# A change to a kernel

A Trainium2 kernel in raw Bass. Each change is traced through the code before it is run; then its result is given, and at the end why.

## The inputs

From the reference program:

~~~python
kernel_name = 'mk_perceiver_d1_seqx_r8_d2a0ea'
~~~

The reference program's inputs, by name, type and shape:

~~~text
x: float32 [128, 32, 128]
ctx_768: float32 [128, 257, 96]
L0_xattn_Wq: float32 [128, 1024]
L0_xattn_Wk: float32 [96, 1024]
L0_xattn_Wv: float32 [96, 1024]
L0_xattn_Wo: float32 [1024, 128]
L0_xattn_bo: float32 [128]
L0_attn_mix_k: float32 [1, 1, 128]
L0_attn_mix_v: float32 [1, 1, 128]
L0_attn_mix_r: float32 [1, 1, 128]
L0_attn_W_key: float32 [128, 128]
L0_attn_W_value: float32 [128, 128]
L0_attn_W_receptance: float32 [128, 128]
L0_attn_W_output: float32 [128, 128]
L0_attn_time_decay: float32 [16]
L0_attn_time_first: float32 [16]
L0_ffn_Wr: float32 [8, 128]
L0_ffn_br: float32 [8]
L0_ffn_W1: float32 [8, 512, 128]
L0_ffn_b1: float32 [8, 512]
L0_ffn_W2: float32 [8, 128, 512]
L0_ffn_b2: float32 [8, 128]
~~~

## The kernel

This version passes the check below. Parts that the changes do not touch are left out, as marked.

~~~python
from contextlib import ExitStack
import concourse.bass as bass
from concourse import mybir
ALU = mybir.AluOpType
ACT = mybir.ActivationFunctionType
AX = mybir.AxisListType
F32 = mybir.dt.float32
F16 = mybir.dt.float16
I32 = mybir.dt.int32
U32 = mybir.dt.uint32
P = 128
EPS = 1e-5
FMAX = 3.4028234663852886e38
def wait(eng, sem, value):
    if isinstance(value, int) and value <= 0:
        return
    eng.wait_ge(sem, value)
class Chain:
    def __init__(self, eng, sem):
        self.eng, self.sem, self.base, self.count = eng, sem, 0, 0
    def at(self, base):
        self.base, self.count = base, 0
    def link(self, ins):
        self.count += 1
        ins.then_inc(self.sem, 1)
        self.eng.wait_ge(self.sem, self.base + self.count)
    def mark(self, ins):
        self.count += 1
        ins.then_inc(self.sem, 1)
def perceiver_layer_kernel(nc, x, ctx, ctxT, WqT, WkT, WvT, Wo, bo, mixT, W4T, WrT, br, W1T, b1T_d, W2T, b2, out):
    B, N, C = x.shape
    _, M, CC = ctx.shape
    HD = WqT.shape[0]
    H = 16
    D = HD // H
    SCALE = float(D) ** -0.5
    TOK = B * N
    G = TOK // P
    GB = P // N
    QT = H * N // P
# ... lines 41 to 45 left out
    CH = 8
    CT = G // CH
    SEQ = CT * GB
    T = CT * P
    E = WrT.shape[1]
    FF = W1T.shape[2]
# ... lines 52 to 54 left out
    MG = 2
# ... lines 56 to 58 left out
    LR = R3 * QT
# ... lines 60 to 69 left out
    FR = 9
    NBLK = E * CAP + NT - CAP
    NBLK += -NBLK * TR % (2 * FR * P) // TR
# ... lines 73 to 79 stand in the diff
    def sem(name):
        return top.enter_context(nc.semaphore(name))
    with top:
        psum = top.enter_context(nc.psum_tensor("bank", [P, 8, 512], F32))
        bank = [psum[:, i, :] for i in range(8)]
        R = sb("R", [P, G, RW])
        X = R[:, :, 0:C]
        identf = sb("identf", [P, P])
# ... lines 88 to 91 left out
        std = sb("std", [P, G])
        rst = sb("rst", [P, G])
        tmpv = sb("tmpv", [P, G])
        varp = sb("varp", [P, G])
        xn = sb("xn", [P, 2, CT, C])
# ... lines 97 to 105 left out
        GQ = G // NQ
        consts = sb("consts", [P, 3, GQ])
# ... lines 108 to 147 left out
        s_var = sem("s_var")
        s_std = sem("s_std")
# ... lines 150 to 178 left out
        s_ql = sem("s_ql")
        s_S = sem("s_S")
        s_nmax = sem("s_nmax")
        s_exp = sem("s_exp")
# ... lines 183 to 190 left out
        s_Tl = sem("s_Tl")
        s_PV = sem("s_PV")
        s_Oh = sem("s_Oh")
        s_Ol = sem("s_Ol")
# ... lines 195 to 200 left out
        s_m = {n: sem("m_" + n) for n in ("w", "zero", "stat", "mv", "rs", "rs2", "xd", "xn", "xT", "xc", "k", "v", "r", "ek", "er", "er1", "sum",
# ... lines 202 to 204 left out
        s_w3r = [sem(f"s_w3r{h}") for h in range(4)]
        s_w3h = sem("s_w3h")
        s_w3l = sem("s_w3l")
        s_small = sem("s_small")
        s_rw = sem("s_rw")
        s_ftab = sem("s_ftab")
# ... lines 211 to 217 left out
        s_sorted = sem("s_sorted")
        s_route = sem("s_route")
        s_f = {n: sem("f_" + n) for n in ("xn", "xT", "xc", "lg", "rt")}
        s_xs = [sem(f"s_xs{u}") for u in range(4)]
        s_store = [sem(f"s_store{u}") for u in range(4)]
        s_t = {n: sem("t_" + n) for n in ("xn", "xT", "xh", "xl", "h", "hr", "hh", "hl", "y", "yb", "out")}
# ... lines 224 to 265 left out
        x3T = asb("x3T", [P, 2, T])
        wrT = asb("wrT", [P, E])
        brb = asb("brb", [P, E])
        lg = asb("lg", [P, G, E])
# ... lines 270 to 278 left out
        w1r = lsb("w1r", [P, E, FF])
        w2fr = lsb("w2fr", [P, E, FF])
        W1h = lsb("W1h", [P, E, FF], F16)
        W1l = lsb("W1l", [P, E, FF], F16)
        W2h = lsb("W2h", [P, E, FF], F16)
        W2l = lsb("W2l", [P, E, FF], F16)
# ... lines 285 to 333 left out
        def pe_scores(n, par, b, s4, tiles):
            wait(nc.tensor, s_cTh, n + 1)
            wait(nc.tensor, s_cT, n + 1)
            for t in tiles:
                wait(nc.tensor, s_exp, QT * n + 1 if t == 3 else QT * (n - 1) + (t or 3) + 1)
# ... lines 339 to 343 left out
        def pe_q(k, c, tok, b=3, free=None):
            wait(nc.tensor, s_ql, k if free is None else free)
# ... lines 346 to 351 left out
        def pe_pv_high(n, par, s8):
            wait(nc.tensor, s_Ol, n)
# ... lines 354 to 359 left out
        def pe_pv_low(n, par, s8, gp, b, pairs):
            wait(nc.tensor, s_Tl, n + 1)
# ... lines 362 to 364 left out
            if b == 0:
                wait(nc.tensor, s_z[gp], 16 * QT * pairs)
            for t in range(QT):
                last = nc.tensor.matmul(bank[6][0:CC, t * P:(t + 1) * P], Z[:, gp, b, t, :], L12[:, par, :],
                                        start=False, stop=(t == QT - 1))
            last.then_inc(s_PV, 1)
        def pe_y(n, part, par):
            wait(nc.tensor, s_res, n - 5)
            if n_static(n) == 5:
                wait(nc.tensor, s_abl, 8)
            for h in range(part * QT, part * QT + QT):
                for k, (o, w) in enumerate(((Oh, Bhi), (Oh, Blo), (Ol, Bhi))):
                    last = nc.tensor.matmul(bank[7][:, 512 - C:512], o[:, par, h, :], w[:, h, :],
                                            start=(h == part * QT and k == 0), stop=(h == part * QT + QT - 1 and k == 2))
            last.then_inc(s_y, 1)
        def pe_probsT(n, par, c):
            wait(nc.tensor, s_Tl, n)
            for t in range(QT):
                last = nc.tensor.transpose(bank[4 + c][:, t * P:(t + 1) * P], Pn[:, par, t, c * P:(c + 1) * P],
                                           identf[:, :])
            last.then_inc(s_T, 1)
        def n_static(n):
            return n if isinstance(n, int) else None
        def exists(n, last=B):
            return not isinstance(n, int) or 0 <= n < last
        def pe_step(it, j):
            n, g, jj, gp = where(it, j)
            if exists(n + 1):
                if (j + 1) % GB == 0:
                    wait(nc.tensor, s_ql, n + 5)
                pe_scores(n + 1, ((j + 1) // GB) % NP2, (j + 1) % GB, (j + 1) % 4, (0, 1, 2))
# ... lines 396 to 406 stand in the diff
                pe_scores(n + 1, ((j + 1) // GB) % NP2, (j + 1) % GB, (j + 1) % 4, (3,))
            if exists(n - 1):
                pe_pv_low(n - 1, (j - 1) % NP2, (j - 1) % NC8, ((j - 1) // GB) % NP2, (j - 1) % GB,
                          it + 1 + (j - 1) // NC8)
            if exists(n - 5):
# ... lines 412 to 421 stand in the diff
                wait(nc.tensor, s_elo, n + 1)
                wait(nc.tensor, s_L12, n)
                nc.tensor.transpose(bankh[7][:, 0:P], e12p[:, n_par(j), :], ident[:, :]).then_inc(s_left, 1)
            pe_mix(it, j, n)
# ... lines 426 to 431 stand in the diff
        UNIT = {4: 1, 6: 2, 8: 3, 10: 4, 12: 5, 14: 6, 21: 7}
        def pe_early(n):
            n = n_static(n)
            if n is not None and -1 <= n < 3:
                k = n + 1
                wait(nc.tensor, s_ql, n + 6)
                wait(nc.tensor, s_wvo, 32)
                for a in range(4):
                    lo, pair = (k % 2) * D, k // 2 * 4 + a
                    last = nc.tensor.matmul(bank[3][0:CC, a * C:(a + 1) * C], wvT[lo:lo + D, pair, :],
                                            wo_r[lo:lo + D, pair, :], start=True, stop=True)
                last.then_inc(s_ab, 1)
            if n in UNIT:
                wait(nc.tensor, s_ql, n + 6)
                wait(nc.tensor, s_xn1, UNIT[n] + 1)
                pe_norm_T(UNIT[n] % 2, 3, s_x1T)
        def act_early(n):
            n = n_static(n)
            if n is not None and -1 <= n < 3:
                k = n + 1
                wait(nc.scalar, s_ab, 5 + k)
                nc.scalar.activation(heads(Bhi, k), bank[3][0:CC, :].rearrange("p (a c) -> p a c", a=4), ACT.Copy)\
# ... lines 454 to 456 left out
            if n == 5:
                wait(nc.scalar, s_w2, 32)
                nc.scalar.activation(nlw[:, :], dcy, ACT.Exp).then_inc(s_texp, 1)
                wait(nc.scalar, s_m["zero"], 5)
# ... lines 461 to 464 left out
        def act_x1h(u):
            wait(nc.scalar, s_x1T, u + 1)
            nc.scalar.activation(x1h[:, T * u:T * (u + 1)], bank[3][:, :], ACT.Copy).then_inc(s_x1h, 1)
        def dve_x1l(u):
            wait(nc.vector, s_x1h, u + 1)
            nc.vector.tensor_tensor(x1l[:, T * u:T * (u + 1)], bank[3][:, :], x1h[:, T * u:T * (u + 1)],
                                    ALU.subtract).then_inc(s_x1l, 1)
# ... lines 472 to 487 left out
        def dve_early(n):
# ... lines 489 to 505 left out
            if n == 7:
                wait(nc.vector, s_texp, 2)
                nc.vector.reciprocal(iap[:, :], apw[:, :]).then_inc(s_tdve, 1)
# ... lines 509 to 514 left out
        def dve_early_end(n):
            n = n_static(n)
            if n is not None and -1 <= n < 3:
                k = n + 1
                wait(nc.vector, s_abh, 5 + k)
                nc.vector.tensor_tensor(heads(Blo, k), bank[3][0:CC, :].rearrange("p (a c) -> p a c", a=4),
                                        heads(Bhi, k), ALU.subtract).then_inc(s_abl, 1)
            if n in UNIT:
                dve_x1l(UNIT[n])
        def pool_rstd1(q):
# ... lines 525 to 529 left out
            nc.gpsimd.tensor_tensor(vep1, mv1[:, sl, 1], consts[:, 0, :], ALU.add).then_inc(s_ln1, 1)
            wait(nc.gpsimd, s_ln1, r + 1)
            nc.gpsimd.tensor_tensor(r0, vep1, consts[:, 1, :], ALU.pow).then_inc(s_ln1, 1)
            nc.gpsimd.tensor_tensor(hv, vep1, consts[:, 1, :], ALU.mult).then_inc(s_ln1, 1)
# ... lines 534 to 538 left out
            nc.gpsimd.tensor_tensor(cr, hv, consts[:, 2, :], ALU.add).then_inc(s_ln1, 1)
            wait(nc.gpsimd, s_ln1, r + 6)
            nc.gpsimd.tensor_tensor(rst1[:, sl], r0, cr, ALU.mult).then_inc(s_rst1, 1)
        def pool_bo(u):
            wait(nc.gpsimd, s_bob, 16)
            wait(nc.gpsimd, s_xn1, u + 1)
            xc = X[:, CT * u:CT * (u + 1), :]
            nc.gpsimd.tensor_tensor(xc, xc, bob[:, :].unsqueeze(1).broadcast_to([P, CT, C]), ALU.add).then_inc(s_bo, 1)
        def pool_early(n):
            n = n_static(n)
# ... lines 549 to 571 left out
        def pool_tables():
# ... lines 573 to 579 left out
                                    pattern=[[-HS, H], [0, HS]], channel_multiplier=1).then_inc(s_tab, 1)
            nc.gpsimd.wait_ge(s_tab, 4)
            nc.gpsimd.affine_select(out=bv, in_=bv, compare_op=ALU.is_ge, fill=0.0, base=HS - 1,
# ... lines 583 to 598 stand in the diff
                last = nc.tensor.matmul(bank[b][:, P + t * E:P + (t + 1) * E], x3T[:, i % 2, t * P:(t + 1) * P],
                                        wrT[:, :], start=True, stop=True)
            last.then_inc(s_f["rt"], 1)
        def act_unit_norm(i):
            wait(nc.scalar, s_f["xT"], i - 1)
            wait(nc.scalar, s_nmr, 1 + max(0, i - UA + 1))
            for t in range(CT):
                k = CT * i + t
# ... lines 607 to 617 stand in the diff
                                    bank[b][:, P:P + CT * E].rearrange("p (t e) -> p t e", e=E),
                                    brb[:, :].unsqueeze(1).broadcast_to([P, CT, E]), ALU.add)\
                .then_inc(s_f["lg"], 1)
        def pe_mix_free(it, j):
            prev = n_static(it)
            prev = None if prev is None else 8 * it + j - 1
            if prev is not None and -1 <= prev < 3:
                wait(nc.tensor, s_abl, 6 + prev)
            if prev in UNIT:
                wait(nc.tensor, s_x1l, UNIT[prev] + 1)
            if j == 0 and chunk(it, 4) is not None:
                wait(nc.tensor, s_m["res"], it - 3)
            if j == 1 and chunk(it, 2) is not None:
                wait(nc.tensor, s_m["xc"], it - 1)
            if j == 2 and chunk(it, 2) is not None:
                wait(nc.tensor, s_m["ek"], it - 1)
            if j == 3 and chunk(it, 2) is not None:
                wait(nc.tensor, s_m["esum"], it - 1)
            if j == 4 and chunk(it, 2) is not None:
                wait(nc.tensor, s_m["ekv"], it - 1)
            if j == 5 and chunk(it, 2) is not None:
                wait(nc.tensor, s_m["er"], it - 1)
            if j == 6 and chunk(it, 3) is not None:
                wait(nc.tensor, s_m["res"], it - 2)
        def pe_mix_bank(it, j, n):
            if exists(n + 5):
# ... lines 644 to 650 stand in the diff
                c = it - 2
                pe_mix_bank(it, j, n)
                wait(nc.tensor, s_m["xn"], c + 1)
                for t in range(MG):
                    last = nc.tensor.transpose(bank[3][:, t * P:(t + 1) * P], xn2[:, t, :], identf[:, :])
                last.then_inc(s_m["xT"], 1)
            if j == 1 and chunk(it, 2) is not None:
                c = it - 2
                pe_mix_bank(it, j, n)
                wait(nc.tensor, s_m["xc"], c + 1)
                if n_static(it) == 2:
# ... lines 662 to 692 left out
        def act_step(it, j):
            n, g, jj, gp = where(it, j)
            if exists(n - 1):
                wait(nc.scalar, s_PV, n - 2)
                for c in range(MC):
                    wait(nc.scalar, s_T, MC * (n - 1) + c + 1)
                    nc.scalar.activation(Th[:, n_par(j - 1), c, :], bank[4 + c][:, :], ACT.Copy).then_inc(s_Th, 1)
            for t in range(QT):
# ... lines 701 to 705 left out
                if exists(n + 1):
                    if t == 0:
                        wait(nc.scalar, s_elo, n)
                    wait(nc.scalar, s_nmax, (QT - 1) * (n + 1) + max(t, 1))
                    nc.scalar.activation(Pe[:, n_par(j + 1), t, :], bank[SB[t]][:, 0:M], ACT.Exp,
                                         bias=nmax[:, n_par(j + 1), t:t + 1],
# ... lines 712 to 719 stand in the diff
                wait(nc.scalar, s_PV, n)
                nc.scalar.activation(Oh[:, ((j - 1) // GB) % NP2, :, ((j - 1) % GB) * N:((j - 1) % GB + 1) * N],
# ... lines 722 to 731 stand in the diff
        def act_mix(it, j):
            if j == 0 and chunk(it, 2) is not None:
                c = it - 2
                wait(nc.scalar, s_m["k"], c)
                wait(nc.scalar, s_m["xm"], c)
                wait(nc.scalar, s_m["xT"], c + 1)
                nc.scalar.activation(xT33[:, :, 1:N + 1], time(bank[3][:, 0:MT]), ACT.Copy).then_inc(s_m["xc"], 1)
# ... lines 739 to 743 left out
            if j == 2 and chunk(it, 2) is not None:
# ... lines 745 to 748 left out
                nc.scalar.activation(esum[:, :], bank[3][:, 0:MT], ACT.Copy).then_inc(s_m["esum"], 1)
            if j == 4 and chunk(it, 2) is not None:
# ... lines 751 to 756 left out
                nc.scalar.activation(er1[:, :], er[:, :], ACT.Copy, bias=1.0).then_inc(s_m["er1"], 1)
        def q_view(buf, par, c):
            return buf[:, par, :, c * P:(c + 1) * P].rearrange("p b (h t) -> p h b t", h=QT)
        def act_q(k, par, c, b=3):
            wait(nc.scalar, s_q, k + 1)
            wait(nc.scalar, s_S, QT * (k - c) - QT * GB)
            nc.scalar.activation(q_view(qh, par, c), bank[b][0:CC, :].rearrange("p (h b t) -> p h b t", h=QT, b=GB),
                                 ACT.Copy).then_inc(s_qh, 1)
        def dve_q(k, par, c, b=3):
            wait(nc.vector, s_qh, k + 1)
            nc.vector.tensor_tensor(q_view(ql, par, c), bank[b][0:CC, :].rearrange("p (h b t) -> p h b t", h=QT, b=GB),
                                    q_view(qh, par, c), ALU.subtract).then_inc(s_ql, 1)
        def dve_step(it, j):
            n, g, jj, gp = where(it, j)
            if exists(n + 1):
                wait(nc.vector, s_S, QT * (n + 1) + 2)
                nc.vector.tensor_reduce(nmax[:, n_par(j + 1), 0:2], psum[:, 0:2, 0:M], AX.X, ALU.max, negate=True)\
                    .then_inc(s_nmax, 1)
            if exists(n - 1):
                wait(nc.vector, s_Th, MC * n)
                nc.vector.tensor_tensor(Tl[:, n_par(j - 1), :, :], psum[:, 4:4 + MC, :], Th[:, n_par(j - 1), :, :],
                                        ALU.subtract).then_inc(s_Tl, 1)
            for t in (2, 3):
# ... lines 780 to 783 left out
                if exists(n + 1):
                    wait(nc.vector, s_S, QT * (n + 1) + t + 1)
# ... lines 786 to 793 left out
            if exists(n + 1):
                wait(nc.vector, s_exp, QT * (n + 2))
                wait(nc.vector, s_pn, n)
                nc.vector.reciprocal(rsum[:, n_par(j + 1), :], sums[:, n_par(j + 1), :]).then_inc(s_rs, 1)
# ... lines 798 to 800 left out
            if exists(n):
                wait(nc.vector, s_left, n + 1)
                wait(nc.vector, s_PV, n - 1)
# ... lines 804 to 814 stand in the diff
                nc.vector.tensor_tensor(Ol[sl], bank[6][0:CC, :].rearrange("p (h t) -> p h t", h=H), Oh[sl],
# ... lines 816 to 824 stand in the diff
                wait(nc.vector, s_res, GB * (g - 1))
                wait(nc.vector, s_m["mv"], g - 3)
                wait(nc.vector, s_m["xd"], it - 1)
# ... lines 828 to 881 left out
        def dve_mix_c(it, j):
            if j == 1 and chunk(it, 3) is not None:
# ... lines 884 to 886 left out
                nc.vector.reciprocal(rec[:, :], denm[:, :]).then_inc(s_m["rec"], 1)
        def dve_mix_end(it, j):
            if j == 5 and chunk(it, 3) is not None:
                c = it - 3
                wait(nc.vector, s_m["y"], c + 1)
                xc = X[:, bass.ds(MG * c, MG), :]
                nc.vector.tensor_tensor(xc, xc, bank[3][:, 0:MT].rearrange("p (t c) -> p t c", t=MG), ALU.add)\
# ... lines 894 to 901 left out
        def pool_prep(n, s8, par, b):
            wait(nc.gpsimd, s_PV, n - 7)
            nc.gpsimd.tensor_tensor(chi[:, s8, :, :], raw[:, par, b, :, :],
                                    one[:, 0:1].unsqueeze(2).broadcast_to([P, MC, CC]), ALU.mult)\
                .then_inc(s_chi, 1)
            wait(nc.gpsimd, s_chi, n + 1)
            nc.gpsimd.tensor_tensor(clo[:, s8, :, :], raw[:, par, b, :, :], chi[:, s8, :, :], ALU.subtract)\
                .then_inc(s_clo, 1)
        def pool_cT(n, s4, par, b):
            wait(nc.gpsimd, s_cTh, n + 1)
            nc.gpsimd.tensor_tensor(cT[:, s4, 1, 0:M], rawT[:, par, b, :], cT[:, s4, 0, 0:M], ALU.subtract)\
                .then_inc(s_cT, 1)
        def pool_step(it, j):
            n, g, jj, gp = where(it, j)
            if exists(n + 1):
# ... lines 917 to 919 left out
                nc.gpsimd.tensor_tensor(Pn[:, par, :, :], Pe[:, par, :, :],
                                        rsum[:, par, :].unsqueeze(2).broadcast_to([P, QT, M]), ALU.mult)\
# ... lines 922 to 925 left out
                e12 = e12p[:, par, 0:LR].rearrange("p (r t) -> p r t", t=QT)
                nc.gpsimd.tensor_tensor(e12[:, 0:R3:2, :], lastcol.unsqueeze(1).broadcast_to([P, 2, QT]),
                                        one[:, 0:1].unsqueeze(2).broadcast_to([P, 2, QT]), ALU.mult).then_inc(s_ehi, 1)
                wait(nc.gpsimd, s_ehi, n + 2)
                nc.gpsimd.tensor_tensor(e12[:, 1, :], lastcol, e12[:, 0, :], ALU.subtract).then_inc(s_elo, 1)
            if exists(n + 4):
# ... lines 932 to 934 left out
                if (j + 4) % GB == 0:
                    wait(nc.gpsimd, s_ctxT[((j + 4) // GB) % NP2],
                         16 * (it + 1 + ((j + 4) // GB - ((j + 4) // GB) % NP2) // NP2))
# ... lines 938 to 943 stand in the diff
            mix_out(nc.gpsimd, it, j)
            mix_xm(nc.gpsimd, it, j)
            mix_states(nc.gpsimd, it, j)
        def pool_norm2(it, j):
            if j == 5 and chunk(it, 1) is not None:
# ... lines 949 to 952 left out
                nc.gpsimd.tensor_tensor(vep[:, :], mv[:, :, 1], consts[:, 0, 0:MG], ALU.add).then_inc(s_m["rs"], 1)
                wait(nc.gpsimd, s_m["rs"], r + 1)
                nc.gpsimd.tensor_tensor(rs0[:, :], vep[:, :], consts[:, 1, 0:MG], ALU.pow).then_inc(s_m["rs"], 1)
                nc.gpsimd.tensor_tensor(rsv[:, :], vep[:, :], consts[:, 1, 0:MG], ALU.mult).then_inc(s_m["rs"], 1)
# ... lines 957 to 961 left out
                nc.gpsimd.tensor_tensor(rsc[:, :], rsv[:, :], consts[:, 2, 0:MG], ALU.add).then_inc(s_m["rs"], 1)
                wait(nc.gpsimd, s_m["rs"], r + 6)
                wait(nc.gpsimd, s_m["xT"], c)
                nc.gpsimd.tensor_tensor(rst2[:, :], rs0[:, :], rsc[:, :], ALU.mult).then_inc(s_m["rs2"], 1)
            if j == 6 and chunk(it, 1) is not None:
                c = it - 1
                nc.gpsimd.tensor_tensor(xd[:, :, :], X[:, bass.ds(MG * c, MG), :],
                                        mv[:, :, 0:1].broadcast_to([P, MG, C]), ALU.subtract).then_inc(s_m["xd"], 1)
                wait(nc.gpsimd, s_m["rs2"], c + 1)
                wait(nc.gpsimd, s_m["xd"], c + 1)
                nc.gpsimd.tensor_tensor(xn2[:, :, :], xd[:, :, :], rst2[:, :].unsqueeze(2).broadcast_to([P, MG, C]),
                                        ALU.mult).then_inc(s_m["xn"], 1)
        def mix_dx(eng, it, j):
            if j == 0 and chunk(it, 2) is not None:
                c = it - 2
                wait(eng, s_m["xc"], c + 1)
                eng.tensor_tensor(time(dx[:, :]), xT33[:, :, 1:N + 1], xT33[:, :, 0:N], ALU.subtract)\
# ... lines 979 to 986 left out
        def mix_xm(eng, it, j):
            if j == 1 and chunk(it, 2) is not None:
# ... lines 989 to 992 left out
                eng.tensor_tensor(mdx[:, :, :], dx[:, :].unsqueeze(1).broadcast_to([P, 2, MT]),
                                        mix[:, 1:3].unsqueeze(2).broadcast_to([P, 2, MT]), ALU.mult).then_inc(s_m["mdx"], 1)
# ... lines 995 to 998 left out
        def mix_states(eng, it, j):
            if j == 2 and chunk(it, 2) is not None:
                c = it - 2
                wait(eng, s_m["cs"], 4 * c)
                wait(eng, s_m["esum"], c + 1)
                eng.tensor_tensor(time(fab[:, 1, :]), time(esum[:, :]), over_seqs(iap[:, 1:N + 1]), ALU.mult)\
                    .then_inc(s_m["fab"], 1)
            if j == 3 and chunk(it, 2) is not None:
                c = it - 2
                wait(eng, s_m["ekv"], c + 1)
                eng.tensor_tensor(time(fab[:, 0, :]), time(ekv[:, :]), over_seqs(iap[:, 1:N + 1]), ALU.mult)\
                    .then_inc(s_m["fab"], 1)
            if j in (4, 5) and chunk(it, 2) is not None:
                c, k = it - 2, 5 - j
                wait(eng, s_m["sst"], 2 * c)
                wait(eng, s_m["cs"], 4 * c + 2 * (j - 3))
                wait(eng, s_m["st"], 2 * c + j - 4)
                eng.tensor_tensor(time(sraw[:, k, :]), cs[:, k, :, 0:N], over_seqs(apw[:, 0:N]), ALU.mult)\
                    .then_inc(s_m["st"], 1)
        LIT = B // 8
        def pipeline(eng, step):
# ... lines 1020 to 1022 left out
            with eng.Fori(4, LIT - 1) as it:
                for j in range(-1, 7):
                    step(it, j)
            for j in range(-1, 7):
                step(LIT - 1, j)
            for j in range(-1, 5):
                step(LIT, j)
        def drain(step, it, a, b):
            for j in range(a, b):
                step(it, j)
        def time(a):
            return a.rearrange("p (s n) -> p s n", n=N)
        def over_seqs(a):
            return a.unsqueeze(1).broadcast_to([P, MS, N])
# ... lines 1037 to 1048 left out
        ln3 = Chain(nc.vector, s_lnc)
        def dve_var(a, b, part):
            wait(nc.vector, s_m["stat3"], b)
            wait(nc.vector, s_rst1, NQ)
            st = stats[:, a:b, :]
            ln3.mark(nc.vector.tensor_tensor(tmpv[:, a:b], st[:, :, 1], st[:, :, 4], ALU.add))
            ln3.mark(nc.vector.tensor_tensor(std[:, a:b], st[:, :, 1], st[:, :, 4], ALU.subtract))
            ln3.link(nc.vector.tensor_tensor(rst[:, a:b], st[:, :, 2], st[:, :, 5], ALU.add))
            ln3.mark(nc.vector.tensor_scalar(mean[:, a:b], tmpv[:, a:b], 0.5, None, ALU.mult))
            ln3.link(nc.vector.scalar_tensor_tensor(varp[:, a:b], std[:, a:b], 0.25, std[:, a:b], ALU.mult, ALU.mult))
# ... lines 1059 to 1070 stand in the diff
            ln3.link(nc.vector.tensor_tensor(rst[:, a:b], rst[:, a:b], tmpv[:, a:b], ALU.mult))
            nc.vector.scalar_tensor_tensor(nmr[:, a:b], mean[:, a:b], -1.0, rst[:, a:b], ALU.mult, ALU.mult)\
                .then_inc(s_nmr, 1)
            nc.vector.tensor_copy(R[:, a:b, C + 1], mean[:, a:b]).then_inc(s_row, 1)
            nc.vector.tensor_copy(R[:, a:b, C + 2], rst[:, a:b]).then_inc(s_row, 1)
        def dve_norm(i):
            wait(nc.vector, s_f["xT"], i - 1)
            for t in range(CT):
                k = CT * i + t
                last = nc.vector.tensor_scalar(xn[:, i % 2, t, :], X[:, k, :], mean[:, k:k + 1], rst[:, k:k + 1],
                                               ALU.subtract, ALU.mult)
            last.then_inc(s_f["xn"], 1)
        rank = Chain(nc.vector, s_route)
        def dve_hot(a, b):
            wait(nc.vector, s_ftab, 7)
            l, q, w, m = lg[:, a:b, :], eq[:, a:b, :], wt[:, a:b, :], mx[:, a:b]
            wide = [P, b - a, E]
            rank.link(nc.vector.tensor_reduce(m, l, AX.X, ALU.max))
            rank.link(nc.vector.tensor_tensor(q, l, m.unsqueeze(2).broadcast_to(wide), ALU.is_equal))
            rank.link(nc.vector.tensor_tensor(w, q, desc[:, :].unsqueeze(1).broadcast_to(wide), ALU.mult))
            rank.link(nc.vector.tensor_reduce(m, w, AX.X, ALU.max))
            nc.vector.tensor_tensor(hot[:, a:b, :], w, m.unsqueeze(2).broadcast_to(wide), ALU.is_equal).then_inc(s_hot, 1)
        def dve_rank(a, b, half):
            wait(nc.vector, s_hot, half + 1)
            wait(nc.vector, s_cnt, 2 * half + 2)
            rank.link(nc.vector.tensor_copy(cnt[:, a + 1:b + 1, :].rearrange("p g e -> p (g e)"),
# ... lines 1097 to 1104 left out
            wait(nc.vector, s_route, rank.count)
            q = eq[:, a:b, :]
            rank.link(nc.vector.tensor_tensor(q, bank[0][:, 0:(b - a) * E].rearrange("p (g e) -> p g e", e=E),
                                              run[:, a:b, :], ALU.add))
            rank.link(nc.vector.tensor_tensor(q, q, hot[:, a:b, :], ALU.mult))
            rank.link(nc.vector.tensor_reduce(posf[:, a:b], q, AX.X, ALU.add))
            nc.vector.tensor_copy(pos[:, a:b], posf[:, a:b]).then_inc(s_pos, 1)
            if half == 0:
                rank.link(nc.vector.tensor_copy(cnt[:, b, :], run[:, b, :]))
# ... lines 1114 to 1120 left out
        def pe_norm_T(par, b, s):
            for t in range(CT):
                last = nc.tensor.transpose(bank[b][:, t * P:(t + 1) * P], xn[:, par, t, :], identf[:, :])
            last.then_inc(s, 1)
        @block.sync
        def _(sp):
# ... lines 1127 to 1136 left out
            def load_z(g, par):
                wait(sp, s_PV, GB * (g - 1))
                for t in range(QT):
                    sp.dma_start(Z[t:LR:QT, par, :, t, :], zdram[:, bass.ds(GB * g, GB), :]).then_inc(s_z[par], 16)
# ... lines 1141 to 1146 left out
            sp.dma_start(bob[:, :], bo.rearrange("(o c) -> o c", o=1).broadcast_to([P, C])).then_inc(s_bob, 16)
# ... lines 1148 to 1150 left out
            for r, part in enumerate((c256h, c256h, c256l)):
                sp.dma_start(zdram[r], part[:, :]).then_inc(s_zd, 16)
# ... lines 1153 to 1162 left out
            sp.dma_start(brb[:, :], br.rearrange("(o e) -> o e", o=1).broadcast_to([P, E])).then_inc(s_rw, 16)
# ... lines 1164 to 1173 left out
            sp.dma_start(b2b[:, :, 0:C], b2.rearrange("(o e) d -> o e d", o=1).broadcast_to([P, E, C])).then_inc(s_w3, 16)
            for h in range(4):
                e2 = slice(E // 4 * h, E // 4 * (h + 1))
                sp.dma_start(w1r[:, e2, :], W1T[:, e2, :]).then_inc(s_w3r[h], 16)
                sp.dma_start(w2fr[:, e2, :], W2T[:, e2, :]).then_inc(s_w3r[h], 16)
            sp.wait_ge(s_te, 1)
            block_of = [sp.value_load(blki[0:1, s:s + 1], min_val=0, max_val=NBLK - 1) for s in range(NT)]
            sp.wait_ge(s_sorted, 16 * G)
# ... lines 1182 to 1191 left out
        def _(pool):
            nc.gpsimd.memset(identf[:, :], 0.0).then_inc(s_id, 1)
# ... lines 1194 to 1197 left out
            for i, value in enumerate((EPS, -0.5, 1.5)):
                nc.gpsimd.memset(consts[:, i, :], value).then_inc(s_m["zero"], 1)
            pool.wait_ge(s_const, 1)
            nc.gpsimd.tensor_copy(ident[:, :], identf[:, :]).then_inc(s_const, 1)
            nc.gpsimd.memset(e12p[:, :, :], 0.0).then_inc(s_raw0, 1)
            pool.wait_ge(s_m["zero"], 3)
# ... lines 1204 to 1208 left out
            nc.gpsimd.tensor_tensor(c256l[:, :], c256[:, :], c256h[:, :], ALU.subtract).then_inc(s_ch, 1)
# ... lines 1210 to 1218 left out
            drain(pool_norm2, LIT, 5, 7)
# ... lines 1220 to 1229 left out
            for half, (a, b) in enumerate(((0, GA), (GA, G))):
                pool.wait_ge(s_row, 3 if half == 0 else 7)
                pool.wait_ge(s_pos, half + 1)
                for g in range(a, b):
                    nc.gpsimd.indirect_dma_start(sorted_rows, bass.IndirectOffsetOnAxis(ap=pos[:, g:g + 1], axis=0),
                                                 R[:, g, :], None, bounds_check=NBLK * TR - 1).then_inc(s_sorted, 16)
            pool.wait_ge(s_te, 1)
            def pool_tile(it, u, expert):
# ... lines 1238 to 1240 left out
                if exists(s + 1, NT):
# ... lines 1242 to 1245 left out
                    nc.gpsimd.tensor_tensor(yb[:, w, :, :], xs[:, w, :, 0:C + 1],
                                            b2b[:, bass.ds(e, 1), :].broadcast_to([P, SUB, C + 1]), ALU.add)\
# ... lines 1248 to 1256 left out
        def _(act):
            for k in range(4):
                act.wait_ge(s_ab, k + 1)
                nc.scalar.activation(heads(Ahi, k), bank[4 + k][:, 0:4 * CC].rearrange("p (a c) -> p a c", a=4), ACT.Copy,
# ... lines 1261 to 1263 left out
            for b in range(GB - 1):
                act_cT(b, b, 0, b)
            for c in range(GB):
# ... lines 1267 to 1285 stand in the diff
                s = UN * it + u
                if exists(s, NT):
                    v = u % 2
# ... lines 1289 to 1296 left out
                if exists(s + 2, NT):
                    wait(act, s_t["h"], SUB * (s + 1))
                    wait(act, s_t["xT"], s + 3)
                    nc.scalar.activation(xsh[:, u % 2, :], bank[0][:, 0:TR], ACT.Copy).then_inc(s_t["xh"], 1)
                if exists(s, NT):
                    wait(act, s_t["y"], s - 3)
# ... lines 1303 to 1311 stand in the diff
            pe_warm(16)
            pe.wait_ge(s_w, 32)
            for k in range(4):
                for a in range(4):
                    lo, pair = (k % 2) * D, k // 2 * 4 + a
                    last = nc.tensor.matmul(bank[4 + k][:, a * CC:(a + 1) * CC], wqT[lo:lo + D, pair, :],
                                            wkT[lo:lo + D, pair, :], start=True, stop=True)
                last.then_inc(s_ab, 1)
            pe_warm(10)
            pe.wait_ge(s_xn1, 1)
            pe_norm_T(0, 3, s_x1T)
            pe_warm(6)
            pe.wait_ge(s_abl, 4)
            pe.wait_ge(s_x1l, 1)
            for c in range(GB):
# ... lines 1327 to 1346 stand in the diff
                if exists(s, NT):
                    e = expert(u)
                    wait(pe, s_t["xl"], s + 1)
                    wait(pe, s_t["hr"], s - 1)
                    pe.wait_ge(s_w3l, 2 * E)
                    for f in range(FC):
                        for k, (w, a) in enumerate(((W1h, xsh), (W1h, xsl), (W1l, xsh))):
# ... lines 1354 to 1358 left out
                if exists(s + 2, NT):
                    wait(pe, s_t["xn"], s + 3)
                    wait(pe, s_t["xl"], s + 2)
                    for m in range(SUB):
                        last = nc.tensor.transpose(bank[0][:, m * P:(m + 1) * P], xsn[:, v, m, :], identf[:, :])
                    last.then_inc(s_t["xT"], 1)
                if exists(s - 2, NT):
# ... lines 1366 to 1368 left out
                    pe.wait_ge(s_w3l, 2 * E)
                    for f in range(FC):
                        for k, (a, w) in enumerate(((hh, W2h), (hl, W2h), (hh, W2l))):
                            for m in range(SUB):
                                last = nc.tensor.matmul(bank[6 + m][:, 0:C], a[:, (u - 2) % UN, f, m * P:(m + 1) * P],
                                                        w[:, bass.ds(e, 1), f * P:(f + 1) * P].rearrange("p o c -> p (o c)"),
# ... lines 1375 to 1380 stand in the diff
            for k in range(4):
                dve.wait_ge(s_abh, k + 1)
                nc.vector.scalar_tensor_tensor(heads(Alo, k), bank[4 + k][:, 0:4 * CC].rearrange("p (a c) -> p a c", a=4),
                                               SCALE, heads(Ahi, k), ALU.mult, ALU.subtract).then_inc(s_abl, 1)
# ... lines 1385 to 1387 left out
            for c in range(GB):
                dve_q(c, 0, c, QB[c])
            pipeline(nc.vector, dve_step)
# ... lines 1391 to 1396 stand in the diff
            drain(dve_step, LIT + 1, -1, 1)
            mix_dx(nc.vector, LIT + 1, 0)
# ... lines 1399 to 1423 stand in the diff
            r = rank
            r.link(nc.vector.tensor_tensor(gt[:, :, :], run[:, G, :].unsqueeze(2).broadcast_to([P, E, CAP]), kk[:, :, :],
                                           ALU.is_gt))
            r.link(nc.vector.tensor_reduce(tiles[:, :], gt[:, :, :], AX.X, ALU.add))
            r.mark(nc.vector.tensor_scalar(spare[:, :], tiles[:, :], -1.0, float(CAP), ALU.mult, ALU.add))
            r.link(nc.vector.tensor_tensor_scan(ends[:, :], onesr[:, 0:E], tiles[:, :], 0.0, ALU.mult, ALU.add))
            r.link(nc.vector.tensor_tensor(ge[:, :, :], ti[:, :, :], ends[:, :].unsqueeze(1).broadcast_to([P, NL, E]),
                                           ALU.is_ge))
            r.link(nc.vector.tensor_tensor(gew[:, :, :], ge[:, :, :], spare[:, :].unsqueeze(1).broadcast_to([P, NL, E]),
                                           ALU.mult))
            r.link(nc.vector.tensor_reduce(blkf[:, :], gew[:, :, :], AX.X, ALU.add))
            r.link(nc.vector.tensor_tensor(blki[:, :], blkf[:, :], si[:, :], ALU.add))
            r.link(nc.vector.tensor_reduce(te[:, :], ge[:, :, :], AX.X, ALU.add))
            r.link(nc.vector.tensor_scalar(tep[:, :], te[:, :], float(E - 1), None, ALU.min))
            digit = lambda k: tep[:, k:NL:PK]
            r.link(nc.vector.tensor_copy(pkf[:, :], digit(PK - 1)))
# ... lines 1440 to 1451 stand in the diff
                if exists(s + 2, NT):
                    v = u % 2
                    wait(dve, s_t["h"], SUB * (s + 1))
                    wait(dve, s_t["xh"], s + 3)
                    nc.vector.tensor_tensor(xsl[:, v, :], bank[0][:, 0:TR], xsh[:, v, :], ALU.subtract)\
# ... lines 1457 to 1465 left out
                if exists(s + 3, NT):
                    v, w = (u + 1) % 2, (u + 3) % UN
                    wait(dve, s_xs[w], 16 * (it + 1 + (u + 3) // UN))
                    wait(dve, s_t["xT"], s + 2)
                    for m in range(SUB):
                        last = nc.vector.tensor_scalar(xsn[:, v, m, :], xs[:, w, m, 0:C], xs[:, w, m, C + 1:C + 2],
                                                       xs[:, w, m, C + 2:C + 3], ALU.subtract, ALU.mult)
                    last.then_inc(s_t["xn"], 1)
                if exists(s, NT):
                    wait(dve, s_t["y"], s - 3)
                    wait(dve, s_t["hh"], s + 1)
                    nc.vector.tensor_tensor(hl[:, u % UN, :, :], hr[:, u % 2, :, :], hh[:, u % UN, :, :], ALU.subtract)\
# ... lines 1478 to 1480 left out
def kernel(**inputs):
# ... lines 1482 to 1487 left out
    B, M, CC = ctx.shape
    C = given['x'].shape[2]
    main = ctx[:, :M - 1].reshape(B, (M - 1) // 2, 2, CC).transpose(0, 3, 2, 1).reshape(B, CC, M - 1)
    w1, w2 = given['L0_ffn_W1'], given['L0_ffn_W2']
    E, FF, _ = w1.shape
# ... lines 1493 to 1498 left out
        _np.stack(per_channel, axis=1),
# ... lines 1500 to 1516 left out
~~~

## The check

Each version is built for the chip and then run in the instruction-level simulator with its race detector on. The run must end, and the outputs must be finite and agree with the reference within bounds. A version can fail by a data race, a semaphore race, a deadlock, NaN or inf, wrong values, a read of memory that it has not written, or a refusal by the build. The simulator fills memory that was never written with NaN and refuses most reads of bytes that still belong to an earlier tile. The race detector takes semaphore waits and drains, with what follows from them, as order. Queue order serves between TensorE's matmuls and transposes, except in the row-tile case below; on another engine it does not order a compute instruction's write after an earlier compute instruction's read, whatever the distance. It also counts as data races, when nothing orders them, two engines on one PSUM bank and 32-partition quadrant, reads included; two matmuls from different row tiles of one tiling mode into one bank and quadrant; and two Pool instructions in which different Q7 cores both read or both write the same 16 partitions, the cores being counted from each operand's start partition. A wait on an engine's compute instruction covers its earlier compute instructions. Most reads of SBUF or PSUM bytes last written under another tensor's name are refused, padding included.

## Change 1, to the kernel above

~~~diff
--- before.py
+++ after.py
@@ -73,7 +73,6 @@
     NF = NBLK * TR // (FR * P)
     GA = G * 3 // 4
     UA = GA // CT
-    U0 = 8 * (B // 8) - 3
     top = ExitStack()
     def sb(name, shape, dt=F32):
         return top.enter_context(nc.sbuf_tensor(name, shape, dt))
@@ -396,11 +395,6 @@
             if exists(n + 5):
                 pe_mix_free(it, j)
                 pe_q(n + 5, (j + 1) % GB, bass.ds(P * (g + 1 + (jj + 1) // GB), P))
-            elif unit_at(n) is not None:
-                wait(nc.tensor, s_ql, B)
-                wait(nc.tensor, s_f["xc"], unit_at(n))
-                pe_mix_free(it, j)
-                pe_unit_T(unit_at(n), 3)
             if exists(n - 1):
                 pe_pv_high(n - 1, (j - 1) % NP2, (j - 1) % NC8)
             if exists(n + 1):
@@ -412,10 +406,7 @@
                 if jj == 1:
                     wait(nc.tensor, s_Ol, GB * g)
                 wait(nc.tensor, s_L12, n if n_static(n) is None else min(n, B))
-                wait(nc.tensor, s_f["lg"], units_before(n - 1))
                 pe_y(n, (jj + 3) % GB, gp if jj == 0 else 1 - gp)
-            if unit_at(n - 1) is not None:
-                pe_unit_logits(unit_at(n - 1), 7)
             if exists(n):
                 wait(nc.tensor, s_pn, n + 1)
                 pe_probsT(n, n_par(j), 0)
@@ -426,6 +417,11 @@
             pe_early(n)
             if exists(n):
                 pe_probsT(n, n_par(j), 1)
+            if n_static(n) == B + 3:
+                pe_unit_T(0)
+            if n_static(n) == B + 4:
+                pe_unit_T(1)
+                pe_unit_logits(0)
         def chunk(it, back):
             c = it - back
             return c if exists(c, MCH) else None
@@ -583,16 +579,19 @@
                                     pattern=[[HS, H], [0, HS]], channel_multiplier=-1).then_inc(s_tab, 1)
             nc.gpsimd.memset(xT33[:, :, 0:1], 0.0).then_inc(s_m["zero"], 1)
             nc.gpsimd.memset(cs[:, :, :, 0:1], 0.0).then_inc(s_m["zero"], 1)
-        def unit_at(n):
-            n = n_static(n)
-            return n - U0 if n is not None and U0 <= n < U0 + UA else None
-        def units_before(n):
-            n = n_static(n)
-            return 0 if n is None else min(max(n - U0, 0), UA)
-        def pe_unit_T(i, b):
+        LB = (0, 1, 2, 6)
+        def x3_bank(i):
+            return 4 + i % 2
+        def pe_unit_T(i):
+            wait(nc.tensor, s_Tl, B)
+            wait(nc.tensor, s_f["xc"], i - 1)
             wait(nc.tensor, s_f["xn"], i + 1)
-            pe_norm_T(i % 2, b, s_f["xT"])
-        def pe_unit_logits(i, b):
+            pe_norm_T(i % 2, x3_bank(i), s_f["xT"])
+        def pe_unit_logits(i):
+            b = LB[i % 4]
+            wait(nc.tensor, s_exp, QT * B)
+            wait(nc.tensor, s_Ol, B)
+            wait(nc.tensor, s_f["lg"], i - 3)
             wait(nc.tensor, s_f["xc"], i + 1)
             wait(nc.tensor, s_rw, 32)
             for t in range(CT):
@@ -607,11 +606,12 @@
                 last = nc.scalar.activation(xn[:, i % 2, t, :], X[:, k, :], ACT.Identity, bias=nmr[:, k:k + 1],
                                             scale=rst[:, k:k + 1])
             last.then_inc(s_f["xn"], 1)
-        def act_unit_x3T(i, b):
+        def act_unit_x3T(i):
             wait(nc.scalar, s_f["rt"], i - 1)
             wait(nc.scalar, s_f["xT"], i + 1)
-            nc.scalar.activation(x3T[:, i % 2, :], bank[b][:, :], ACT.Copy).then_inc(s_f["xc"], 1)
-        def dve_unit_logits(i, b):
+            nc.scalar.activation(x3T[:, i % 2, :], bank[x3_bank(i)][:, :], ACT.Copy).then_inc(s_f["xc"], 1)
+        def dve_unit_logits(i):
+            b = LB[i % 4]
             wait(nc.vector, s_rw, 32)
             wait(nc.vector, s_f["rt"], i + 1)
             nc.vector.tensor_tensor(lg[:, CT * i:CT * (i + 1), :],
@@ -644,7 +644,6 @@
                 wait(nc.tensor, s_ql, n + 6)
             else:
                 wait(nc.tensor, s_ql, B)
-                wait(nc.tensor, s_f["xc"], units_before(n + 1))
                 pe_mix_free(it, j)
         def pe_mix(it, j, n):
             if j == 0 and chunk(it, 2) is not None:
@@ -712,8 +711,6 @@
                                          accum_out=sums[:, n_par(j + 1), t:t + 1]).then_inc(s_exp, 1)
                 if t == 0 and exists(n + 5):
                     act_q(n + 5, (gp + 1 + (jj + 1) // GB) % NP2, (j + 1) % GB)
-                if t == 0 and unit_at(n) is not None:
-                    act_unit_x3T(unit_at(n), 3)
             if exists(n - 1):
                 if (j - 1) % GB == 0:
                     wait(nc.scalar, s_y, GB * (g - 1))
@@ -722,10 +719,11 @@
                                      bank[6][0:CC, :].rearrange("p (h t) -> p h t", h=H), ACT.Copy).then_inc(s_Oh, 1)
             act_mix(it, j)
             act_early(n)
-            if n_static(n) == U0 - 3:
-                act_std(0, GA, 0)
-            if unit_at(n + 1) is not None:
-                act_unit_norm(unit_at(n + 1))
+            if n_static(n) in (B + 2, B + 3, B + 4):
+                i = n_static(n) - B - 2
+                act_unit_norm(i)
+                if i:
+                    act_unit_x3T(i - 1)
         def act_cT(n, s4, par, b):
             wait(nc.scalar, s_S, QT * (n - 3))
             nc.scalar.activation(cT[:, s4, 0, 0:M], rawT[:, par, b, :], ACT.Copy).then_inc(s_cTh, 1)
@@ -804,11 +802,8 @@
                 nc.vector.tensor_copy(L12[:, n_par(j), :], bankh[7][:, 0:P]).then_inc(s_L12, 1)
             if exists(n - 5):
                 wait(nc.vector, s_y, n - 4)
-                wait(nc.vector, s_f["rt"], units_before(n))
                 tile = X[:, bass.ds(g - (2 if jj == 0 else 1), 1), :].rearrange("p o c -> p (o c)")
                 nc.vector.tensor_tensor(tile, tile, bank[7][:, 512 - C:512], ALU.add).then_inc(s_res, 1)
-            if unit_at(n - 1) is not None:
-                dve_unit_logits(unit_at(n - 1), 7)
             if exists(n - 1):
                 wait(nc.vector, s_Oh, n)
                 sl = (slice(None), ((j - 1) // GB) % NP2, slice(None), slice(((j - 1) % GB) * N, ((j - 1) % GB + 1) * N))
@@ -816,9 +811,9 @@
                                         ALU.subtract).then_inc(s_Ol, 1)
             dve_mix_end(it, j)
             dve_early_end(n)
-            if n_static(n) == U0 - 4:
+            if n_static(n) == B - 3:
                 dve_var(0, GA, 0)
-            if n_static(n) == U0 - 2:
+            if n_static(n) == B + 1:
                 dve_rstd(0, GA, 0)
         def dve_stat_waits(it, j, n, g, jj):
             if jj == 1 and exists(g - 2, G):
@@ -938,6 +933,8 @@
                 pool_cT(n + 4, (j + 4) % 4, ((j + 4) // GB) % NP2, (j + 4) % GB)
             pool_mix(it, j)
             pool_early(n)
+            if n_static(n) == B - 1:
+                pool_rst(0, GA, 0)
         def pool_mix(it, j):
             pool_norm2(it, j)
             mix_dx(nc.gpsimd, it, j)
@@ -1059,12 +1056,18 @@
             ln3.link(nc.vector.tensor_scalar(tmpv[:, a:b], rst[:, a:b], 1.0 / C, EPS, ALU.mult, ALU.add))
             nc.vector.tensor_tensor(varp[:, a:b], varp[:, a:b], tmpv[:, a:b], ALU.add).then_inc(s_var, 1)
             wait(nc.vector, s_var, part + 1)
+        def pool_rst(a, b, part):
+            wait(nc.gpsimd, s_var, part + 1)
+            wait(nc.gpsimd, s_m["zero"], 3)
+            nc.gpsimd.tensor_tensor(rst[:, a:b], varp[:, a:b], consts[:, 1, 0:1].broadcast_to([P, b - a]), ALU.pow)\
+                .then_inc(s_std, 1)
         def act_std(a, b, part):
             wait(nc.scalar, s_var, part + 1)
             nc.scalar.activation(std[:, a:b], varp[:, a:b], ACT.Sqrt).then_inc(s_std, 1)
         def dve_rstd(a, b, part):
             wait(nc.vector, s_std, part + 1)
-            ln3.link(nc.vector.reciprocal(rst[:, a:b], std[:, a:b]))
+            if part:
+                ln3.link(nc.vector.reciprocal(rst[:, a:b], std[:, a:b]))
             ln3.link(nc.vector.tensor_tensor(tmpv[:, a:b], rst[:, a:b], rst[:, a:b], ALU.mult))
             ln3.link(nc.vector.tensor_tensor(tmpv[:, a:b], tmpv[:, a:b], varp[:, a:b], ALU.mult))
             ln3.link(nc.vector.tensor_scalar(tmpv[:, a:b], tmpv[:, a:b], -0.5, 1.5, ALU.mult, ALU.add))
@@ -1267,19 +1270,25 @@
                 act_q(c, 0, c, QB[c])
             pipeline(nc.scalar, act_step)
             drain(act_step, LIT, 5, 7)
-            drain(act_step, LIT + 1, -1, 3)
+            for i in range(3, UA):
+                act_unit_norm(i)
+                act_unit_x3T(i - 1)
+            act_unit_x3T(UA - 1)
+            drain(act_step, LIT + 1, -1, 5)
             act_std(GA, GA + CT, 1)
             act_unit_norm(UA)
-            drain(act_step, LIT + 1, 3, 5)
-            act_unit_x3T(UA, 4)
-            for k in range(2 * E):
-                dst, src = ((W1h, w1r), (W2h, w2fr))[k % 2]
-                act.wait_ge(s_w3r[k // 4], 32)
-                nc.scalar.activation(dst[:, k // 2, :], src[:, k // 2, :], ACT.Copy).then_inc(s_w3h, 1)
+            def act_w(ks):
+                for k in ks:
+                    dst, src = ((W1h, w1r), (W2h, w2fr))[k % 2]
+                    act.wait_ge(s_w3r[k // 4], 32)
+                    nc.scalar.activation(dst[:, k // 2, :], src[:, k // 2, :], ACT.Copy).then_inc(s_w3h, 1)
+            act_w(range(0, 8))
             drain(act_step, LIT + 1, 5, 7)
+            act_unit_x3T(UA)
+            act_w(range(8, 2 * E))
             drain(act_step, LIT + 2, -1, 7)
             act_std(GA + CT, G, 2)
-            act_unit_x3T(UA + 1, 5)
+            act_unit_x3T(UA + 1)
             act.wait_ge(s_te, 1)
             act.wait_ge(s_f["lg"], CH)
             def act_tile(it, u, expert):
@@ -1303,9 +1312,9 @@
                     wait(act, s_t["hr"], s + 1)
                     nc.scalar.activation(hh[:, u % UN, :, :], hr[:, u % 2, :, :], ACT.Copy).then_inc(s_t["hh"], 1)
             over_tiles(act, act_tile)
-        def pe_warm(count):
+        def pe_warm(count, b=2):
             for _ in range(count):
-                nc.tensor.matmul(bank[2][:, 0:P], identf[:, :], identf[:, :], start=True, stop=True)
+                nc.tensor.matmul(bank[b][:, 0:P], identf[:, :], identf[:, :], start=True, stop=True)
         @block.tensor
         def _(pe):
             pe.wait_ge(s_const, 2)
@@ -1327,20 +1336,28 @@
                 pe_q(c, c, slice(0, P), QB[c], 0)
             pipeline(nc.tensor, pe_step)
             pe.wait_ge(s_res, GB * G)
-            drain(pe_step, LIT, 5, 7)
+            drain(pe_step, LIT, 5, 6)
+            for i in range(2, UA):
+                pe_unit_T(i)
+                pe_unit_logits(i - 1)
+            pe_unit_logits(UA - 1)
             pe_rank(0, GA, 0)
-            drain(pe_step, LIT + 1, -1, 4)
-            pe_unit_T(UA, 4)
-            drain(pe_step, LIT + 1, 4, 5)
-            pe_unit_logits(UA, 6)
-            drain(pe_step, LIT + 1, 5, 7)
-            drain(pe_step, LIT + 2, -1, 7)
-            pe_unit_T(UA + 1, 5)
-            pe_unit_logits(UA + 1, 2)
+            drain(pe_step, LIT, 6, 7)
+            drain(pe_step, LIT + 1, -1, 6)
+            pe_unit_T(UA)
+            pe_unit_logits(UA)
+            drain(pe_step, LIT + 1, 6, 7)
+            drain(pe_step, LIT + 2, -1, 5)
+            pe_warm(8, 7)
+            drain(pe_step, LIT + 2, 5, 6)
+            pe_warm(6, 7)
+            pe_unit_T(UA + 1)
+            pe_unit_logits(UA + 1)
             pe_rank(GA, G, 1)
             pe.wait_ge(s_f["lg"], CH)
             pe.wait_ge(s_te, 1)
-            pe_warm(32)
+            pe.wait_ge(s_sorted, 16 * G)
+            pe_warm(14)
             def pe_tile(it, u, expert):
                 s = UN * it + u
                 v = u % 2
@@ -1375,6 +1392,13 @@
                                                         start=(f == 0 and k == 0), stop=(f == FC - 1 and k == 2))
                     last.then_inc(s_t["y"], 1)
             over_tiles(pe, pe_tile)
+        def dve_w(ks):
+            for k in ks:
+                hi, lo = ((W1h, W1l), (W2h, W2l))[k % 2]
+                wait(nc.vector, s_w3h, k + 1)
+                src = (w1r, w2fr)[k % 2]
+                nc.vector.tensor_tensor(lo[:, k // 2, :], src[:, k // 2, :], hi[:, k // 2, :], ALU.subtract)\
+                    .then_inc(s_w3l, 1)
         @block.vector
         def _(dve):
             dve_moments1(range(GQ))
@@ -1391,6 +1415,8 @@
             drain(dve_step, LIT, 5, 6)
             mix_states(nc.vector, LIT, 5)
             drain(dve_step, LIT, 6, 7)
+            for i in range(UA):
+                dve_unit_logits(i)
             dve_hot(0, GA)
             dve.wait_ge(s_ftab, 12)
             dve_rank(0, GA, 0)
@@ -1399,25 +1425,27 @@
             mix_xm(nc.vector, LIT + 1, 1)
             drain(dve_step, LIT + 1, 1, 2)
             mix_out(nc.vector, LIT + 1, 1)
-            dve_var(GA, GA + CT, 1)
-            dve_rstd(GA, GA + CT, 1)
             for j in range(2, 4):
                 dve_step(LIT + 1, j)
                 mix_states(nc.vector, LIT + 1, j)
-            for j in range(4, 6):
-                dve_step(LIT + 1, j)
-                mix_states(nc.vector, LIT + 1, j)
-            dve_unit_logits(UA, 6)
+            dve_var(GA, GA + CT, 1)
+            drain(dve_step, LIT + 1, 4, 5)
+            mix_states(nc.vector, LIT + 1, 4)
+            dve_rstd(GA, GA + CT, 1)
+            drain(dve_step, LIT + 1, 5, 6)
+            mix_states(nc.vector, LIT + 1, 5)
+            dve_w(range(0, 4))
             drain(dve_step, LIT + 1, 6, 7)
             drain(dve_step, LIT + 2, -1, 2)
             mix_out(nc.vector, LIT + 2, 1)
+            dve_unit_logits(UA)
             drain(dve_step, LIT + 2, 2, 7)
             dve_var(GA + CT, G, 2)
             dve_rstd(GA + CT, G, 2)
             wait(dve, s_nmr, 3)
             wait(dve, s_lnc, ln3.count)
             dve_norm(UA + 1)
-            dve_unit_logits(UA + 1, 2)
+            dve_unit_logits(UA + 1)
             dve.wait_ge(s_f["lg"], CH)
             dve_hot(GA, G)
             dve_rank(GA, G, 1)
@@ -1440,12 +1468,7 @@
             for k in range(PK - 2, -1, -1):
                 r.link(nc.vector.scalar_tensor_tensor(pkf[:, :], pkf[:, :], float(E), digit(k), ALU.mult, ALU.add))
             nc.vector.tensor_copy(pk[:, :], pkf[:, :]).then_inc(s_te, 1)
-            for k in range(2 * E):
-                hi, lo = ((W1h, W1l), (W2h, W2l))[k % 2]
-                dve.wait_ge(s_w3h, k + 1)
-                src = (w1r, w2fr)[k % 2]
-                nc.vector.tensor_tensor(lo[:, k // 2, :], src[:, k // 2, :], hi[:, k // 2, :], ALU.subtract)\
-                    .then_inc(s_w3l, 1)
+            dve_w(range(4, 2 * E))
             dve.wait_ge(s_te, 1)
             def dve_tile(it, u, expert):
                 s = UN * it + u
~~~

### Trace

1. The hunks, in order.
   - `U0` is removed.
   - `pe_step` loses the bank 3 transposes and bank 7 logits of the final-norm units. It gains `pe_unit_T(0)` at n = B+3 and `pe_unit_T(1)`, `pe_unit_logits(0)` at B+4.
   - Unit transposes move to banks 4 and 5 (`x3_bank`), and logits to `LB = (0, 1, 2, 6)`.
   - `act_unit_x3T` and `dve_unit_logits` follow those banks. `pe_mix_bank` loses an `s_f["xc"]` wait.
   - `act_step` does units 0, 1, 2 at n = B+2 to B+4 and drops `act_std(0, GA, 0)`.
   - `dve_step` loses the `rt` wait and the logits. `dve_var` moves to B-3 and `dve_rstd` to B+1.
   - Pool gains `pool_rst` at B-1, writing `rst` and `s_std`.
   - ACT tail: units 3 to 5, `act_w` in two parts.
   - PE tail: units 2 to 5, warm-ups into bank 7, an `s_sorted` wait.
   - DVE tail: a loop `for i in range(UA): dve_unit_logits(i)` before `dve_hot(0, GA)`, `dve_w` split, `dve_var`/`dve_rstd` later.

2. Sizes. `T` fills bank 3 in `act_x1h` (512 columns), so CT = 4, G = 32, GA = 24, UA = 6. QT = 4, N = 32, GB = 4, B = 128, LIT = 16. With n = 8·it + j, the statically unrolled steps cover n = 119 to 132. B-3 = 125, B-1 = 127, B+1 = 129 and B+2 to B+4 = 130 to 132 all fall inside, so every new hook is emitted once.

3. `pool_rst`. `dve_var(0, 24)` ends by raising and waiting for `s_var`. Pool waits for `s_var` 1, so the DVE accesses to `rst` and `varp` are complete. The exponent is `consts[:, 1, 0:1]`, memset to -0.5 and awaited through `s_m["zero"]` 3; the same Pool `pow` form stands in `pool_rstd1`, in SBUF only. Can another increment meet DVE's wait for `s_std` 1? `act_std(…, 1)` needs `s_var` 2, which DVE raises only after passing that wait. The Newton lines then read `rst` behind `s_std`, and the Python-side chain count adjusts by itself when the reciprocal is skipped. Closed.

4. Banks 4 and 5. The last `pe_probsT` is for n = 127. `wait(nc.tensor, s_Tl, B)` means all 128 low-part subtractions have read them, and each of those waited for `s_Th`. Unit 2 rewrites bank 4 after `s_f["xc"]` 1, the copy of unit 0; unit 5 rewrites bank 5 after `xc` 4, the copy of unit 3. `x3T[:, i % 2]` is rewritten after `rt` i-1. All are ordered.

5. Banks 0, 1, 2, 6. `s_exp` 512 covers the score readers, since each exponential waits for its `s_nmax`; `s_Ol` 128 covers bank 6. Units 4 and 5 reuse banks 0 and 1 after `s_f["lg"]` 1 and 2. Unit 6 uses bank 2 after `lg` 3, and unit 7 uses bank 6 after `lg` 4. The matmuls have disjoint columns and nothing accumulates across them, so clearing the bits does no harm.

6. Can the tail deadlock? ACT at 131 waits for PE's unit 0 transpose after its own `act_mix`. PE at 132 needs `xn` 2, issued by ACT at 131 ahead of that wait. ACT unit 3 comes after its step LIT, 6, while PE has run only LIT, 5; the printed bank 3 waits place the last mix product at j = 5, so no need for PE's j = 6 appears. PE `pe_unit_logits(4)` needs `lg` 1, which DVE gives after its own LIT, 6. `pe_unit_logits(5)` needs `lg` 2. No cycle is found in the printed lines.

7. The DVE tail, traced literally. After `drain(dve_step, LIT, 6, 7)` the queue holds
   `dve_unit_logits(0)` … `dve_unit_logits(5)`, then `dve_hot(0, GA)`.
   Each unit writes `lg[:, CT * i:CT * (i + 1), :]` and increments `s_f["lg"]`, but does not wait for it. `dve_hot` is printed in full: `wait(nc.vector, s_ftab, 7)`, then `rank.link(nc.vector.tensor_reduce(m, l, AX.X, ALU.max))` with `l = lg[:, 0:24, :]`. Unit 5 writes `lg[:, 20:24, :]` in the instruction immediately before that read. Is there a wait that covers the write?

8. Candidates for cover.
   - `s_ftab` is the table semaphore, whose increments stand in left-out lines. No DVE instruction between the unit 5 add and the reduce could raise it on the add's behalf.
   - `rank.link` waits after the reduce, too late.
   - The wait for `rt` 6 before unit 5's add implies PE passed `wait(nc.tensor, s_f["lg"], 2)`, which proves units 0 and 1 only.
   - Units 2 to 5, that is `lg[:, 8:24, :]`, have no completion wait before the reduce.
   
   In the version before, unit 5's logits were added at n = 131, with more DVE steps and waits between. At the other half the code says `dve.wait_ge(s_f["lg"], CH)` before `dve_hot(GA, G)`; here nothing similar stands.

9. Does queue order help? The VectorE page of the Trainium skill states that the pipeline drain does not make a same-engine read-after-write safe, and reports stale reads between consecutive instructions without a semaphore. The detector takes waits and drains as order and, between two compute instructions of one engine, grants queue order only to TensorE's matmuls and transposes, except in the row-tile case. So the add into `lg` and the reduction from it are unordered on every schedule. The suspicion stands.

10. Remaining places. `pe_warm(8, 7)` writes bank 7 after PE waited for `s_res` 128 and, at n = 132, `s_L12` 128, so the readers are done. `s_f["xn"]` gets its eighth increment from DVE only after `rt` 7, so `xn` 7 cannot be met early. `dve_w` waits for `s_w3h` k+1, and 4 + 12 increments give the 16 PE needs. The `lsb` addresses behind the earlier `W1l`/`W2l` writes are left out. PE's `s_sorted` 512 needs only Pool's 32 scatters, which do not need later PE work.

11. Weighing. Bank reuse, semaphore counts and the Pool reciprocal root close. The one fault found is the unwaited read of `lg` in `dve_hot(0, GA)` right behind the last logits add. It needs no special timing for the detector to report it, and no deadlock precedes it. The forecast is a data race on `lg` in SBUF.

Verdict before the run: it fails with a data race (chance of passing: 7 in 100).

### Result

The version failed with a data race.

~~~text
RaceCondition: Single-core race (core 0)
READ(lg) without proper synchronization with prior op WRITE(lg) which is DVE instruction #1762, but this READ is only synchronized with DVE instructions through #1761.
Prior Instruction I-12988 : DVE TensorTensor wait:S[f_rt]>=3 out=[dt.float32@lg_set+64:[[256, 128], [1, 32]]] in=[dt.float32@bank_set+1152:[[4096, 128], [1, 32]], dt.float32@brb_set:[[8, 128], [0, 4], [1, 8]]] op=AluOpType.add  update:S[f_lg]++1
Current Instruction I-12999 : DVE TensorReduce wait:S[s_ftab]>=7 out=[dt.float32@mx_set:[[32, 128], [1, 24]]] in=[dt.float32@lg_set:[[256, 128], [8, 24], [1, 8]]] op=AluOpType.max axis=AxisListType.X  update:S[s_route]++1
~~~

## Trying a fix

Steps 7 and 8 found this fault: the prior write `lg_set+64` behind `f_rt` >= 3 is unit 2's add, the first uncovered, and the current read is the max reduction in `dve_hot(0, GA)`. A repair must supply completion of all `UA` adds before that read.

~~~diff
--- before.py
+++ after.py
@@ -1418,4 +1418,5 @@
             for i in range(UA):
                 dve_unit_logits(i)
+            dve.wait_ge(s_f["lg"], UA)
             dve_hot(0, GA)
             dve.wait_ge(s_ftab, 12)
~~~

The count is 6, raised exactly by units 0 to 5, whose adds precede the wait in the DVE queue; units 6 and 7 come later and cannot fill it. PE issues logits 4 and 5 needing only `lg` 1 and 2, so no new cycle arises. The second half already waits for `CH`. The remaining risk is a fault hidden behind this one, in left-out rank banks or `lsb` overlaps with the earlier `dve_w`. A pass is likely. Chance of passing: 84 in 100.

The patched version passed the check.

The run confirms that one wait for `s_f["lg"]` at `UA` orders all six adds before the reduction, and that no second fault was hidden behind it; the patched version was not run on a chip. This cures the fault and keeps every part of the change. The only other printed call, `dve_hot(GA, G)`, already stands behind a wait for `CH`.

## Why change 1 failed

The deciding rule is the check's: only waits and drains order two VectorE instructions, and queue order does not serve there. Before the change, PE at n = 132 waited for `s_f["lg"]` at `units_before(n - 1)` = 6 ahead of `pe_y`, and DVE then waited for `s_y` 128, which carried all six adds. The Trainium skill's VectorE page reports that one intervening op removed the staleness it measured. Later adds stand between the adds of units 2 to 4 and the reduction, but no VectorE op stands between unit 5's add and it. The reduction reads unit 5's columns last, so this run does not settle whether a chip would read them stale.

The trace in hindsight. The forecast was right, and steps 7 and 8 decided it. Step 8 left vague what had protected the earlier version ("more DVE steps and waits between"); one cover was the removed `lg` wait on PE followed by DVE's `s_y` wait. Step 6 rested partly on left-out lines about bank 3, and step 10 left the `lsb` addresses open. The patched version keeps the bank choices, the Pool root, the semaphore counts and the weight splits, so under the checker those doubts are settled.

To carry over. When a change moves a producer or its consumer on one engine other than TensorE, or drops a wait on another engine, check that some wait or an explicit drain before the read covers the completion of the last producer. The cover may be the producer's own count, a wait on a later compute instruction of its engine, or an indirect chain through another engine, whose counts must reach the last producer.
